# Moving one gather tile in every six packed rounds from the Pool queue to per-row DMAs issued by the scalar engine

A Trainium2 kernel in raw Bass, reviewed for correctness before it was run.

## The reference

~~~python
import numpy as np
import jax
import jax.numpy as jnp
def _softmax(x, axis=-1):
    return jax.nn.softmax(x, axis=axis)
def _gelu(x):
    return jax.nn.gelu(x, approximate=True)
def _silu(x):
    return jax.nn.silu(x)
def _sigmoid(x):
    return jax.nn.sigmoid(x)
def _layernorm(x, axis=-1, eps=1e-05):
    m = jnp.mean(x, axis=axis, keepdims=True)
    v = jnp.var(x, axis=axis, keepdims=True)
    return (x - m) / jnp.sqrt(v + eps)
def _scatter_add(tgt, idx, src, axis=0):
    return tgt.at[idx].add(src)
def _segment_sum(src, seg, n):
    return jax.ops.segment_sum(src, seg, n)
kernel_name = 'mk_gnn_resnorm_d1_gnn_r8_119b18'
def setup_inputs(seed: int=0):
    np.random.seed(seed)
    _w = jnp.asarray
    def _rec_inputs():
        import jax
        import jax.numpy as jnp
        _gk = jax.random.key(seed)
        x = -0.0003713 + 1 * jax.random.normal(jax.random.fold_in(_gk, 1), (12500, 128), jnp.float32)
        _s = jax.random.randint(jax.random.fold_in(_gk, 2), (100000,), 0, 12500, jnp.int32)
        _d = jax.random.randint(jax.random.fold_in(_gk, 3), (100000,), 0, 12500, jnp.int32)
        _loop = jnp.arange(12500, dtype=jnp.int32)
        src = jnp.concatenate([_s, _d, _loop])
        dst = jnp.concatenate([_d, _s, _loop])
        _o = jnp.argsort(dst, stable=True)
        src = src[_o]
        dst = dst[_o]
        edge_type_8 = jax.random.randint(jax.random.fold_in(_gk, 12), (212500,), 0, 8, jnp.int32)
        return (x, src, dst, edge_type_8)
    x, src, dst, edge_type_8 = _rec_inputs()
    def _L0_gnn_setup():
        import jax, jax.numpy as jnp
        import numpy as np
        N_NODES = 12500
        N_EDGES = 75000
        HID = 128
        N_ETYPES = 8
        key = jax.random.key(seed)
        ks = jax.random.split(key, 10)
        s = 1.0 / np.sqrt(HID)
        return {'h': jax.random.normal(ks[0], (N_NODES, HID), dtype=jnp.float32), 'edge_index': jax.random.randint(ks[1], (2, N_EDGES), 0, N_NODES, dtype=jnp.int64), 'edge_type': jax.random.randint(ks[2], (N_EDGES,), 0, N_ETYPES, dtype=jnp.int64), 'message_W': jax.random.uniform(ks[3], (N_ETYPES, HID, HID), jnp.float32, -s, s), 'message_b': jax.random.uniform(ks[4], (N_ETYPES, HID), jnp.float32, -s, s), 'gru_w_ih': jax.random.uniform(ks[5], (3 * HID, HID), jnp.float32, -s, s), 'gru_w_hh': jax.random.uniform(ks[6], (3 * HID, HID), jnp.float32, -s, s), 'gru_b_ih': jax.random.uniform(ks[7], (3 * HID,), jnp.float32, -s, s), 'gru_b_hh': jax.random.uniform(ks[8], (3 * HID,), jnp.float32, -s, s)}
    _L0_gnn_all = _L0_gnn_setup()
    _L0_gnn_in = {k: v for k, v in _L0_gnn_all.items() if k in ('message_W', 'message_b', 'gru_w_ih', 'gru_w_hh', 'gru_b_ih', 'gru_b_hh')}
    del _L0_gnn_all
    return {'x': x, 'src': src, 'dst': dst, 'edge_type_8': edge_type_8, 'L0_gnn_message_W': _L0_gnn_in['message_W'], 'L0_gnn_message_b': _L0_gnn_in['message_b'], 'L0_gnn_gru_w_ih': _L0_gnn_in['gru_w_ih'], 'L0_gnn_gru_w_hh': _L0_gnn_in['gru_w_hh'], 'L0_gnn_gru_b_ih': _L0_gnn_in['gru_b_ih'], 'L0_gnn_gru_b_hh': _L0_gnn_in['gru_b_hh']}
def reference(x, src, dst, edge_type_8, L0_gnn_message_W, L0_gnn_message_b, L0_gnn_gru_w_ih, L0_gnn_gru_w_hh, L0_gnn_gru_b_ih, L0_gnn_gru_b_hh):
    import jax
    import jax.numpy as jnp
    def _L0_gnn_ref(h, edge_index, edge_type, message_W, message_b, gru_w_ih, gru_w_hh, gru_b_ih, gru_b_hh):
        import jax, jax.numpy as jnp
        import numpy as np
        N_NODES = 12500
        N_EDGES = 75000
        HID = 128
        N_ETYPES = 8
        num_nodes = h.shape[0]
        src, dst = (edge_index[0], edge_index[1])
        all_msgs = jnp.einsum('nh,thd->ntd', h, message_W) + message_b
        msg = all_msgs[src, edge_type]
        messages = jax.ops.segment_sum(msg, dst, num_segments=num_nodes)
        gi = messages @ gru_w_ih.T + gru_b_ih
        gh = h @ gru_w_hh.T + gru_b_hh
        i_r, i_z, i_n = jnp.split(gi, 3, axis=-1)
        h_r, h_z, h_n = jnp.split(gh, 3, axis=-1)
        r = jax.nn.sigmoid(i_r + h_r)
        z = jax.nn.sigmoid(i_z + h_z)
        n = jnp.tanh(i_n + r * h_n)
        return (1.0 - z) * n + z * h
    edge_index = jnp.stack([src, dst])
    x = _layernorm(x + _L0_gnn_ref(x, edge_index, edge_type_8, L0_gnn_message_W, L0_gnn_message_b, L0_gnn_gru_w_ih, L0_gnn_gru_w_hh, L0_gnn_gru_b_ih, L0_gnn_gru_b_hh), axis=-1)
    return x
_drawn_inputs = setup_inputs
def setup_inputs(seed=0):
    import zlib
    import numpy as np
    out = dict(_drawn_inputs(seed))
    spreads = {}
    factors = {'L0_gnn_gru_b_ih': 4.308, 'L0_gnn_gru_b_hh': 5.666}
    for name, (base, spread) in spreads.items():
        noise = np.random.default_rng([zlib.crc32(name.encode()), seed]).standard_normal(out[name].shape)
        drawn = base * np.exp(spread * noise) if base else spread * noise
        out[name] = jnp.asarray(drawn.astype(out[name].dtype))
    for name, factor in factors.items():
        out[name] = (out[name] * factor).astype(out[name].dtype)
    return out
~~~

## The kernel before

This version passed the check below.

Parts that the change does not touch are left out, as marked.

~~~python
from contextlib import ExitStack
import concourse.bass as bass
from concourse import mybir
P = 128
F32 = mybir.dt.float32
BF16 = mybir.dt.bfloat16
I32 = mybir.dt.int32
ALU = mybir.AluOpType
ACT = mybir.ActivationFunctionType
AX = mybir.AxisListType.X
EPS = 1e-5
NEWTON = 3
def gnn_kernel(nc, x, src, dst, etype, w_msg, b_msg, w_ih, w_hh, b_ih, b_hh, out):
    ds = bass.ds
    NODES, HID = x.shape
    EDGES = src.shape[0]
    TYPES = w_msg.shape[0]
    NODE_TILES = -(-NODES // P)
    NODE_LAST = NODES - (NODE_TILES - 1) * P
    GATE = 3 * HID
    SPAN = 16
    CODES = SPAN * TYPES
    WINDOW = 64
    LAG = 2
    EARLY = 11
    EARLY_GROUPS = (6, 6, 5)
    EARLY_START = (0, 6, 12)
    EARLY_ROUND = 17
    EARLY_TILES = EARLY * EARLY_ROUND
    EARLY_EDGES = EARLY_TILES * P
    ROW_TILES = 12
    ROW_EDGES = 1625
    ROW_SLOTS = ROW_TILES * P
    ROWS = -(-(EDGES - EARLY_EDGES) // ROW_EDGES)
    ROW_REST = EDGES - EARLY_EDGES - (ROWS - 1) * ROW_EDGES
    PACKED_TILES = ROWS * ROW_TILES
    GROUPS = (6, 5, 5)
    START = (0, 6, 11)
    ROUND = 16
    LAST_TILES = -(-ROW_REST // P)
    USED_TILES = (ROWS - 1) * ROW_TILES + LAST_TILES
    ROUNDS = EARLY + USED_TILES // ROUND
    PACKED_COLS = (ROUNDS - EARLY + 1) * ROUND
    TILES = EARLY_TILES + PACKED_COLS
    LAST = ROUNDS - 1
    COLUMN = EARLY_TILES - EARLY * ROUND
    SPARE_TILE = USED_TILES - 1
    SPARE_COL = EARLY_TILES + SPARE_TILE
    SPARE_SLOT = ROUND
    LAST_WINDOW_TILE = SPARE_TILE - GROUPS[2]
    LAST_ROW, LAST_ROW_SLOT = divmod(LAST_WINDOW_TILE, ROW_TILES)
    assert PACKED_TILES <= PACKED_COLS and SPARE_TILE == (ROUNDS - EARLY) * ROUND and LAST == NODE_TILES - 1 and HID == P
    assert GROUPS[1] < EARLY_GROUPS[1] and SPARE_SLOT < EARLY_ROUND and ROWS == LAST_ROW + 2 and LAST_ROW_SLOT * P >= 512
    LAST_BOUND = -1000.0 * (NODES + LAST_ROW) + LAST * P
    SAMPLE = 16
    REACH = (P + SPAN + SAMPLE) // SAMPLE
    GROUP_REACH = ((EARLY_GROUPS[0] - 1) * P + WINDOW - SPAN + SAMPLE) // SAMPLE
    SAMPLES = ROW_EDGES // SAMPLE + 1
    PART = ROW_EDGES + 2
    WIDE = (SAMPLES - 1 + GROUP_REACH) * SAMPLE + 1
    OVER = WIDE - ROW_EDGES
    LOOPS_MAX = 127
    STAGES = 7
    SRC_BITS, TYPE_BITS, NEXT_BITS = 14, 3, 4
    SHIFT = SRC_BITS + TYPE_BITS + NEXT_BITS
    assert NODES <= 1 << SRC_BITS and LOOPS_MAX < 1 << STAGES and OVER <= ROW_EDGES
    PIECE = ROW_EDGES // 6
    LOOSE = 96
    BLOCKS = -(-EDGES // (P * P))
    EDGE_TILES = -(-EDGES // P)
    FULL = EDGES // P - (BLOCKS - 1) * P
    REST = EDGES % P
    PAD_ROW = NODES + P
    ACC_ROWS = (NODE_TILES + 1) * P
    assert PAD_ROW < ACC_ROWS and NODES + WINDOW <= ACC_ROWS
    LOTS = (0, 36 * P, 57 * P, 78 * P, ACC_ROWS)
    N_MESSAGES_ZERO = 4
    PARTS = 3
    APPLIED = 3 * WINDOW
    TURNED = APPLIED + HID
    TYPE_ROW = 2 * TYPES
    NO_LOOP = float(TYPES)
    acc = nc.dram_tensor("message_rows", (ACC_ROWS, HID), F32, kind="Internal").ap()
    ctx = ExitStack()
    with ctx:
        def sb(name, shape, dt=F32):
            return ctx.enter_context(nc.sbuf_tensor(name, shape, dt))
        def pb(name):
            return ctx.enter_context(nc.psum_tensor(name, [P, 512], F32))
        def sem(name):
            return ctx.enter_context(nc.semaphore(name))
# ... lines 92 to 130 left out
        N_BAD = 20
# ... lines 132 to 159 left out
        messages_T = sb("messages_T", [P, ACC_ROWS])
        rows = sb("rows", [P, EARLY_ROUND, HID])
        rows_second = kinds_T[:, EARLY_TILES:TILES, :].rearrange("p t a -> p (t a)")[:, 0:EARLY_ROUND * HID].rearrange(
            "p (k d) -> p k d", d=HID)
        THIRD = ACC_ROWS - EARLY_ROUND * P
        assert THIRD >= LOTS[3]
        rows_third = messages_T[:, THIRD:ACC_ROWS].rearrange("p (k d) -> p k d", d=HID)
        b_wide = rows_second[:, 0:TYPES, :].rearrange("p t d -> p (t d)")
        node_mask = [sb(f"node_mask{c}", [P, n, WINDOW], BF16) for c, n in enumerate(EARLY_GROUPS)]
        type_mask = [sb(f"type_mask{c}", [P, n, P], BF16) for c, n in enumerate(EARLY_GROUPS)]
        onehot = [sb(f"onehot{c}", [P, n, CODES]) for c, n in enumerate(EARLY_GROUPS)]
        counts = sb("counts", [P, 3, WINDOW])
        loops = sb("loops", [1, P], BF16)
        END_COLS = WINDOW + HID
        last_sums = messages_T[:, 0:TYPES * END_COLS].rearrange("p (t n) -> p t n", t=TYPES)
        last_x_turned = messages_T[:, TYPES * END_COLS:TYPES * END_COLS + P]
        last_x_tile = messages_T[:, TYPES * END_COLS + P:TYPES * END_COLS + P + HID]
        last_messages = messages_T[:, LAST * P:(LAST + 1) * P]
        assert TYPES * END_COLS + P + HID <= (EARLY + 4) * P
        def sets(name, cols, dt=F32):
            return [sb(f"{name}{s}", [P, cols], dt) for s in range(2)]
        x_next = sb("x_next", [P, HID])
        x_turned = sb("x_turned", [P, P])
        x_T = sb("x_T", [P, P])
        messages = sb("messages", [P, P])
        x_tile = sets("x_tile", HID)
        out_tile = sets("out_tile", HID)
        t_y = sets("t_y", HID)
        rz = sets("rz", 2 * HID)
# ... lines 189 to 200 left out
        G_COLS = BLOCKS * P
# ... lines 202 to 249 left out
        bias_split = sem("bias_split")
        bias_in = sem("bias_in")
        banks_zero = sem("banks_zero")
        messages_zero = sem("messages_zero")
# ... lines 254 to 256 left out
        bad_ready = sem("bad_ready")
        bad_summed = sem("bad_summed")
        fits_ready = sem("fits_ready")
        carried = sem("carried")
        loops_zero = sem("loops_zero")
        rel_words_ready = sem("rel_words_ready")
        fields_ready = sem("fields_ready")
        fields_turned = sem("fields_turned")
        fields_copied = sem("fields_copied")
        tiles_first_ready = sem("tiles_first_ready")
        tiles_first_in = sem("tiles_first_in")
        packed_code_ready = sem("packed_code_ready")
        packed_offset_ready = sem("packed_offset_ready")
        offset_spread = sem("offset_spread")
        offset_added = sem("offset_added")
        gathered = [sem(f"gathered{c}") for c in range(3)]
        gathered_ahead = [sem(f"gathered_ahead{c}") for c in range(3)]
        gathered_last = [sem(f"gathered_last{k}") for k in range(ROUND + 1)]
        masks_ready = [sem(f"masks_ready{c}") for c in range(3)]
        onehot_ready = [sem(f"onehot_ready{c}") for c in range(3)]
        tiles_done = [sem(f"tiles_done{c}") for c in range(3)]
        sums_read = [sem(f"sums_read{c}") for c in range(3)]
        sums_copied = [sem(f"sums_copied{c}") for c in range(3)]
# ... lines 280 to 335 left out
        N_FILLED = 3
        ROOT_STEPS = 3 + 2 * NEWTON
        PACK = ("rise", "differ", "first", "keep", "wrong", "worst", "shift", "next", "kinds", "low", "word",
                *(f"{name}{b}" for b in range(STAGES) for name in ("moves", "moved")),
                "src", "type", "next_kind", "shifts", "rel")
        AT = {name: 6 * (n + 1) for n, name in enumerate(PACK)}
        N_CONSTS = 7
        N_ZEROED = 9
        DST_DMAS, ROW_DMAS, N_WEIGHTS = 7, 4, 7
        N_TURNED = 4
        FIELDS = 4
        CHUNKS = ROW_TILES // 4
        FIELD_STEPS = {(EARLY - 3 + n // 6, n // 2 % 3): (n, n + 1) for n in range(0, 12, 2)}
        G_TURNS = [(a, b0, min(4, BLOCKS - b0)) for a in range(3) for b0 in range(0, BLOCKS, 4)]
        offset_lots = [(row, a, min(row.shape[1], SPARE_TILE + 1 - a))
                       for row, a in ((gate_bias, 0), (bias_rest, 512), (bi_row, 1024))]
        assert offset_lots[-1][1] + offset_lots[-1][2] == SPARE_TILE + 1
        def load_flag(engine):
            engine.wait_ge(fits_ready, 1)
            return nc.values_load(fits[0:1, 0:1], engines=[engine.engine], min_val=0, max_val=1,
                                  skip_runtime_bounds_check_because="it is a product of comparisons")
        def early(r):
            return isinstance(r, int) and r < EARLY
        def groups(r):
            if early(r):
                return tuple((c, EARLY_GROUPS[c], EARLY_START[c]) for c in range(3))
            return tuple((c, GROUPS[c], START[c]) for c in range(3))
        def column(r, start):
            return r * EARLY_ROUND + start if early(r) else r * ROUND + (COLUMN + start)
        def packed(r, start):
            return r * ROUND + (start - EARLY * ROUND)
        def since(r, first):
            return not isinstance(r, int) or r >= first
        def of(j):
            return int(isinstance(j, int) and j == NODE_TILES - 1)
        def each_round(engine, body, packed_body):
            for r in range(EARLY + 1):
                body(r)
            with engine.Fori(EARLY + 1, LAST) as r:
                packed_body(r)
        def each_node_tile(engine, body):
            body(0)
            with engine.Fori(1, NODE_TILES) as j:
# ... lines 379 to 388 left out
        def rz_done(j):
            alone = NODE_TILES - 2
            return j + 1 + alone if isinstance(j, int) and j >= alone else (j + 1) * 2
        def wait_used(engine, semaphore, count):
            if not (isinstance(count, int) and count == 0):
                engine.wait_ge(semaphore, count)
        @block.sync
        def _(sp):
# ... lines 397 to 434 left out
            sp.wait_ge(zeroed, N_ZEROED)
            sp.dma_start(w_ih_rows[:, :, :], w_ih.rearrange("(a p) h -> p a h", p=P)).then_inc(weights_in, 16)
            sp.dma_start(w_hh_rows[:, :, :], w_hh.rearrange("(a p) h -> p a h", p=P)).then_inc(weights_in, 16)
            sp.dma_start(w_type[:, :, :], w_msg.rearrange("t h d -> h t d")).then_inc(weights_in, 16)
# ... lines 439 to 442 left out
            def load_x(j, n=P):
                wait_used(sp, xt_ready, j)
                sp.dma_start(x_next[0:n, :], x[ds(j * P, n), :]).then_inc(x_in, 16)
            def load_x_tile(j, n=P):
                wait_used(sp, out_ready, j)
                sp.dma_start(x_tile[0][0:n, :], x[ds(j * P, n), :]).then_inc(x_tile_in, 16)
            def load_bias():
                sp.wait_ge(bias_split, 1)
                for n in range(PARTS):
                    sp.dma_start(bias_parts[n:n + 1, :], bias_part[n][0:1, :]).then_inc(bias_in, 16)
            def store_out(j, n=P, s=0):
                sp.wait_ge(out_ready, j + 1)
                sp.dma_start(out[ds(j * P, n), :], out_tile[s][0:n, :]).then_inc(out_stored, 16)
            def round_(r):
                load_x(r)
                store_out(r - LAG - 1)
                load_x_tile(r - LAG)
            flag = load_flag(sp)
            with sp.If(flag):
                last = NODE_TILES - 1
                load_x(0)
                load_x_tile(0)
                sp.dma_start(x_tile[1][0:NODE_LAST, :], x[last * P:NODES, :]).then_inc(last_x_tile_in, 16)
                load_bias()
                load_x(1)
                sp.wait_ge(packing, AT["next"])
                with nc.allow_non_contiguous_dma(reason="the kind of the edge that follows the early ones"):
                    sp.dma_start(kinds_T[P - 1:P, EARLY_TILES - 1, 1:2], moves_f[0:1, 0:1]).then_inc(carried, 16)
                load_x(2)
                for r in range(LAG + 1, EARLY - 1):
                    round_(r)
                sp.wait_ge(tiles_first_ready, 1)
                sp.wait_ge(fields_turned, CHUNKS)
                sp.dma_start(first_packed[0:1, 0:PACKED_TILES].rearrange("o (r k) -> o r k", k=ROW_TILES),
                             row_tiles_first[0:ROWS, :]).then_inc(tiles_first_in, 16)
                sp.wait_ge(fields_turned, FIELDS * CHUNKS)
                sp.dma_start(loops_words.rearrange("o (p c) -> o p c", c=WINDOW),
                             zeros_f[0:ACC_ROWS // 2 // WINDOW, 0:WINDOW]).then_inc(loops_zero, 16)
                for r in range(EARLY - 1, EARLY + 1):
                    round_(r)
                for r in range(EARLY + 1, LAST):
                    round_(r)
                load_x(last, NODE_LAST)
                store_out(last - LAG - 1)
                load_x_tile(last - LAG)
                sp.dma_start(last_x_tile, x[(last - 1) * P:last * P, :]).then_inc(last_x_tile_in, 16)
                store_out(last - LAG)
                store_out(last - 1)
                store_out(last, NODE_LAST, 1)
                sp.wait_ge(out_stored, 16 * NODE_TILES)
            with sp.Else():
                def load_blocks(a, values):
# ... lines 495 to 507 left out
                def load_acc(j):
                    wait_used(sp, g_acc_copied, j)
                    sp.dma_start(g_acc[:, :], acc[ds(j * P, P), :]).then_inc(g_acc_in, 16)
                def finish(j, n=P):
                    load_x(j, n)
# ... lines 513 to 522 left out
        def _(pool):
# ... lines 524 to 527 left out
            nc.gpsimd.iota(row_bound[:], pattern=[[4 * P // ROUND, 3]], base=P * (EARLY - LAG + 1),
                           channel_multiplier=ROW_TILES * P // ROUND).then_inc(consts, 1)
            nc.gpsimd.iota(spare_i[:], pattern=[[0, 1]], base=NODES, channel_multiplier=1).then_inc(consts, 1)
            pool.wait_ge(consts, 6)
            nc.gpsimd.affine_select(out=ident[:], in_=ident[:], compare_op=ALU.not_equal, fill=1.0, base=0,
                                    pattern=[[-1, P]], channel_multiplier=1)
# ... lines 534 to 540 left out
            def gather_early(r, c, n, start):
                if r >= 3:
                    pool.wait_ge(tiles_done[c], 1 if r == 3 else r)
                if r == 2:
                    pool.wait_ge(gathered_ahead[c], n * 16)
                for k in range(start, start + n):
                    column = r * EARLY_ROUND + k
                    gather((rows, rows_second, rows_third)[r if r < 3 else 0][:, k, :], src_T[:, column:column + 1],
                           (gathered_ahead if r in (1, 2) else gathered)[c])
            def gather_packed(r):
                for c, n, start in groups(r):
                    pool.wait_ge(tiles_done[c], r)
                    for k in range(start, start + n):
                        a = column(r, k)
                        gather(rows[:, k, :], src_T[:, a:a + 1], gathered_last[k] if r == LAST else gathered[c])
            pool.wait_ge(first_index_in, 16)
            gather(rows[:, 0, :], first_index[:, 0:1], gathered[0])
            pool.wait_ge(src_ready, 1)
            for c, n, start in groups(0):
                gather_early(0, c, n - (c == 0), start + (c == 0))
            pool.wait_ge(src_ready, 2)
            for c, n, start in groups(1):
                gather_early(1, c, n, start)
            flag = load_flag(pool)
            with pool.If(flag):
                pool.wait_ge(src_ready, 3)
                for r in range(2, EARLY):
                    for c, n, start in groups(r):
                        gather_early(r, c, n, start)
                pool.wait_ge(fields_copied, CHUNKS)
                for r in range(EARLY, ROUNDS):
                    gather_packed(r)
                pool.wait_ge(tiles_done[2], EARLY)
                gather(rows[:, SPARE_SLOT, :], src_T[:, SPARE_COL:SPARE_COL + 1], gathered_last[SPARE_SLOT])
            with pool.Else():
                pool.wait_ge(messages_zero, N_MESSAGES_ZERO)
                nc.gpsimd.dma_start(acc.rearrange("(p r) d -> p (r d)", p=P), messages_T[:, :]).then_inc(g_added, 16)
                pool.wait_ge(g_added, 16)
                with pool.Fori(1, EDGE_TILES + 1) as due:
                    pool.wait_ge(fits_ready, 1)
                    pool.wait_ge(g_idx_ready, due)
                    nc.gpsimd.indirect_dma_start(
                        out=g_rows[:, :], out_offset=None, in_=x[:, :],
                        in_offset=bass.IndirectOffsetOnAxis(ap=g_idx[:, 0:1], axis=0),
                    ).then_inc(g_gathered, 16)
                    pool.wait_ge(fits_ready, 1)
                    pool.wait_ge(g_sum_copied, due)
                    nc.gpsimd.indirect_dma_start(
                        out=acc[:, :], out_offset=bass.IndirectOffsetOnAxis(ap=g_row[:, 0:1], axis=0),
                        in_=g_sum[:, :], in_offset=None, compute_op=ALU.add,
                    ).then_inc(g_added, 16)
                    pool.wait_ge(g_added, (due + 1) * 16)
        @block.scalar
        def _(act):
# ... lines 595 to 635 left out
            def copy_sums(r, c):
                act.wait_ge(tiles_done[c], r + 1)
                wait_used(act, applied, r)
                last_window = isinstance(r, int) and r == LAST and c == 2
# ... lines 640 to 673 left out
            def copy_loops(r):
                act.wait_ge(loops_added, r - (EARLY - 2))
                if since(r, EARLY + 1):
                    act.wait_ge(spread_done, r - EARLY)
                copy(loops[:, :], loops_T[:, ds((r - 1) * P, P)]).then_inc(loops_ready, 1)
            def copy_messages(j, nodes_added):
                act.wait_ge(*nodes_added)
                wait_used(act, gates_ready, j)
                copy(messages[:, :], messages_T[:, ds(j * P, P)]).then_inc(messages_ready, 1)
            def finish_rz(j):
                s = of(j)
                act.wait_ge(gates_ready, j + 1)
                if not s:
                    wait_used(act, zd_ready, j)
                if isinstance(j, int) and j >= NODE_TILES - 2:
# ... lines 689 to 692 left out
            def finish_n(j):
                s = of(j)
                act.wait_ge(pre_ready, j + 1)
                if not s:
                    wait_used(act, h_ready, j)
                nc.scalar.activation(update_room(j)[1][:, :], t_pre[s][:, :], ACT.Tanh).then_inc(n_ready, 1)
            def fields_as_floats(r):
                for n, name in ((0, "src"), (2, "type"), (3, "next_kind")):
                    act.wait_ge(packing, AT[name])
                    copy(part(n).bitcast(F32)[:, 0:ROW_SLOTS], part(n)[:, 0:ROW_SLOTS]).then_inc(fields_ready, 1)
            def copy_field(n):
                field, chunk = divmod(n, CHUNKS)
                END = EARLY_TILES + PACKED_TILES
                act.wait_ge(fields_turned, n + 1)
                to = (src_T[:, EARLY_TILES:END], rel_T[:, EARLY_TILES:END],
                      kinds_T[:, EARLY_TILES:END, 0], kinds_T[:, EARLY_TILES:END, 1])[field]
                copy(to.rearrange("p (r k) -> p k r", k=ROW_TILES)[:, 4 * chunk:4 * chunk + 4, :],
                     turn[:, 0:4 * ROWS].rearrange("p (k r) -> p k r", k=4)).then_inc(fields_copied, 1)
            def round_(r):
                if since(r, LAG + 1):
                    finish_rz(r - LAG - 1)
# ... lines 714 to 718 left out
                if isinstance(r, int) and r == 4:
                    zero_lot(len(LOTS) - 2)
                if isinstance(r, int) and r == EARLY - 3:
                    fields_as_floats(r)
                for c, _, _ in groups(r):
                    copy_sums(r, c)
                    for n in FIELD_STEPS.get((r, c), ()) if isinstance(r, int) else ():
                        copy_field(n)
                    if c == 0 and since(r, EARLY):
                        copy_loops(r)
                    if c == 1 and since(r, LAG) and not since(r, EARLY + 1):
                        copy_messages(r - LAG, (added, r))
            def packed_round(r):
                finish_rz(r - LAG - 1)
                copy_x_T(r - LAG)
                finish_n(r - LAG - 1)
                for c in range(3):
                    act.wait_ge(tiles_done[c], r + 1)
                    if c == 0:
                        copy_counts(r)
                    copy_sums(r, c)
                    if c == 1:
                        copy_loops(r)
            def last_round():
                r = LAST
                finish_rz(r - LAG - 1)
                copy_x_T(r - LAG)
                finish_n(r - LAG - 1)
                copy_counts(r)
                copy_sums(r, 0)
                copy_loops(r)
                act.wait_ge(xt_ready, r + 1)
                copy(last_x_turned, xt).then_inc(x_turned_ready, 1)
# ... lines 752 to 757 left out
                copy_sums(r, 2)
                finish_rz(r - 1)
                finish_n(r - 1)
                finish_rz(r)
                finish_n(r)
            flag = load_flag(act)
            with act.If(flag):
                act.wait_ge(turned_copied, N_TURNED)
                zero_counts().then_inc(banks_zero, 1)
                each_round(act, round_, packed_round)
                last_round()
            with act.Else():
                zero_lot(len(LOTS) - 2)
                for n, (a, b0, nb) in enumerate(G_TURNS):
                    if b0 == 0:
                        act.wait_ge(g_raw_in, 48 * (a + 1))
                        copy(g_raw_f[:, :], work[:, 3 * G_COLS:4 * G_COLS]).then_inc(g_raw_f_ready, 1)
                    act.wait_ge(g_turned, n + 1)
                    copy((g_src_T, g_type_T, g_dst_T)[a][:, b0 * P:(b0 + nb) * P],
                         agg[n % 3][:, 0:nb * P]).then_inc(g_turned_copied, 1)
                with act.Fori(0, EDGE_TILES) as i:
                    act.wait_ge(g_xt_ready, i + 1)
                    copy(g_rows_T[:, :], agg[0][:, 0:P]).then_inc(g_xt_copied, 1)
                    act.wait_ge(g_sum_ready, i + 1)
                    copy(g_sum[:, :], msg[:, 0:HID]).then_inc(g_sum_copied, 1)
                with act.Fori(0, NODE_TILES) as j:
                    act.wait_ge(g_acc_turned, j + 1)
                    copy(messages_T[:, ds(j * P, P)], agg[0][:, 0:P]).then_inc(g_acc_copied, 1)
                def finish(j):
                    act.wait_ge(xt_ready, j + 1)
# ... lines 788 to 794 left out
        def _(dve):
            steps = [0]
            def step(ins):
                steps[0] += 1
                ins.then_inc(prep, 1)
# ... lines 800 to 810 left out
            def pack_slots(name, make):
                pack(name, make, ROW_SLOTS, ROW_SLOTS // 6)
            nc.vector.memset(work[LOOSE:ROWS, ROW_REST:WIDE], NODES).then_inc(filled, 1)
            for values in (src_row, type_row):
                nc.vector.memset(values[LOOSE:ROWS, ROW_REST:PART], 0).then_inc(filled, 1)
# ... lines 816 to 827 left out
            step(nc.vector.memset(rows012[:], 0.0))
            nc.vector.memset(rows012[0:PARTS, :], 1.0).then_inc(zeroed, 1)
            step(nc.vector.memset(extremes[:], 0.0))
            nc.vector.memset(x_tile[1][:, :], 0.0).then_inc(zeroed, 1)
# ... lines 832 to 943 left out
            def make_onehot(r, c):
                n, start = (EARLY_GROUPS[c], EARLY_START[c]) if early(r) else (GROUPS[c], START[c])
                wait_used(dve, tiles_done[c], r)
                nc.vector.tensor_tensor(
                    onehot[c][:, 0:n, :], code_T[:, ds(column(r, start), n)].unsqueeze(2).broadcast_to([P, n, CODES]),
# ... lines 949 to 989 left out
            def make_messages(j, due):
# ... lines 991 to 993 left out
                nc.vector.tensor_tensor(messages[:, :], messages_T[:, ds(j * P, P)], msg[:, APPLIED:TURNED],
                                        ALU.add).then_inc(messages_ready, 1)
            def newton_start(j, step):
                s = of(j)
                if step == 0:
# ... lines 999 to 1002 left out
                return nc.vector.tensor_scalar(rstd[s][:, :].bitcast(I32), half_bits[s][:, :], -1.0,
                                               float(0x5F3759DF - (1 << 22) - (1 << 31)), ALU.mult, ALU.add)
            def newton_step(j, step):
                s = of(j)
                if step == 0:
# ... lines 1008 to 1113 left out
            def number_packed():
# ... lines 1115 to 1131 left out
                for row, a, n in offset_lots:
                    nc.vector.tensor_copy(row[0:1, 0:n], offset_packed[0:1, a:a + n]).then_inc(packed_offset_ready, 1)
                dve.wait_ge(packed_code_ready, 1)
                for lot, (_, a, n) in enumerate(offset_lots):
                    cols = slice(EARLY_TILES + a, EARLY_TILES + a + n)
                    dve.wait_ge(offset_spread, lot + 1)
                    nc.vector.tensor_tensor(rel_T[:, cols], rel_T[:, cols], turn[:, 0:n], ALU.add).then_inc(offset_added, 1)
                dve.wait_ge(offset_added, len(offset_lots))
            def mark_last_tile():
                cols, k = slice(SPARE_COL, SPARE_COL + 1), GROUPS[1]
# ... lines 1142 to 1147 left out
                nc.vector.tensor_tensor(
# ... lines 1149 to 1151 left out
                    ALU.is_equal).then_inc(last_tile_ready, 1)
                dve.wait_ge(tiles_done[1], EARLY)
                nc.vector.tensor_tensor(
                    onehot[1][:, k:k + 1, :], code_T[:, cols].unsqueeze(2).broadcast_to([P, 1, CODES]),
                    codes[:, 0:CODES].unsqueeze(1).broadcast_to([P, 1, CODES]), ALU.is_equal).then_inc(last_tile_ready, 1)
            def prepare(r):
# ... lines 1158 to 1171 left out
                elif r == EARLY - 1:
                    number_packed()
            def round_(r):
                make_onehot(r, 1)
                make_onehot(r, 2)
# ... lines 1177 to 1195 left out
                if isinstance(r, int) and r == EARLY:
                    mark_last_tile()
                    dve.wait_ge(messages_zero, N_MESSAGES_ZERO)
            def packed_round(r):
                make_onehot(r, 1)
                make_onehot(r, 2)
# ... lines 1202 to 1254 left out
            with dve.Else():
                dve.wait_ge(type_in, ROW_DMAS * 16)
                for a, value in enumerate((0, 0, PAD_ROW)):
                    if a > 0:
                        dve.wait_ge(g_turned_copied, a * (len(G_TURNS) // 3))
                    nc.vector.memset(g_raw[:, BLOCKS - 1, :], value).then_inc(g_pad, 1)
                for c in range(2):
                    dve.wait_ge(gathered_ahead[c], EARLY_GROUPS[c] * 16)
                nc.vector.memset(b_wide[:, :], 0.0).then_inc(g_bias_zero, 1)
                split_bias()
                dve.wait_ge(codes_ready, 1)
                dve.wait_ge(g_turned_copied, len(G_TURNS))
                STEPS = 6 + TYPES
                with dve.Fori(0, EDGE_TILES) as i:
# ... lines 1269 to 1273 left out
                    dve.wait_ge(g_added, (i + 1) * 16)
                    nc.vector.tensor_copy(g_idx[:, :], g_src_T[:, ds(i, 1)]).then_inc(g_idx_ready, 1)
                    g(nc.vector.tensor_copy(g_col[:, :], g_dst_T[:, ds(i, 1)]))
                    nc.vector.tensor_copy(g_wide[:, :], g_col[:, 0:1].broadcast_to([P, P])).then_inc(g_wide_ready, 1)
# ... lines 1278 to 1302 left out
        def _(pe):
# ... lines 1304 to 1348 left out
            def count_tiles(r, offs):
                if r == 0:
                    pe.wait_ge(banks_zero, 1)
                for c, n, start in groups(r):
                    pe.wait_ge(masks_ready[c], r + 1)
                    for k in range(n):
                        if early(r):
                            last = nc.tensor.matmul(cnt[:, ds(offs[c][k] + c * WINDOW, SPAN)], type_mask[c][:, k, :],
                                                    node_mask[c][:, k, 0:SPAN], start=False, stop=True, skip_group_check=True)
                        else:
                            last = nc.tensor.matmul(cnt[:, c * WINDOW:(c + 1) * WINDOW], type_mask[c][:, k, :],
                                                    node_mask[c][:, k, :], start=k == 0, stop=True, skip_group_check=True)
                if isinstance(r, int) and r == LAST:
                    pe.wait_ge(last_tile_ready, 2)
                    last = nc.tensor.matmul(cnt[:, 2 * WINDOW:3 * WINDOW], type_mask[1][:, GROUPS[1], :],
                                            node_mask[1][:, GROUPS[1], :], start=False, stop=True, skip_group_check=True)
                last.then_inc(counted, 1)
            def landed(r, c):
                if r < EARLY:
                    return max(1, r - 1) * EARLY_GROUPS[c]
                return (EARLY - 2) * EARLY_GROUPS[c] + (r - EARLY + 1) * GROUPS[c]
            def sum_tiles(r, c, offs):
                _, n, start = groups(r)[c]
                if r > 0:
                    pe.wait_ge(sums_copied[c], r)
                pe.wait_ge(onehot_ready[c], r + 1)
                ahead = isinstance(r, int) and r in (1, 2)
                place = (rows, rows_second, rows_third)[r] if ahead else rows
                if ahead:
                    pe.wait_ge(gathered_ahead[c], r * n * 16)
                elif r < LAST:
                    pe.wait_ge(gathered[c], landed(r, c) * 16)
                for k in range(n):
                    if r == LAST:
                        pe.wait_ge(gathered_last[start + k], 16)
                    last = nc.tensor.matmul(agg[c][:, ds(offs[c][k] * TYPES, CODES)],
                                            place[:, start + k, :],
                                            onehot[c][:, k, :], start=False, stop=True, skip_group_check=True)
                if isinstance(r, int) and r == LAST and c == 2:
                    pe.wait_ge(last_tile_ready, 3)
                    pe.wait_ge(gathered_last[SPARE_SLOT], 16)
                    last = nc.tensor.matmul(agg[2][:, ds(offs[3][0] * TYPES, CODES)], rows[:, SPARE_SLOT, :],
                                            onehot[1][:, GROUPS[1], :], start=False, stop=True, skip_group_check=True)
                last.then_inc(tiles_done[c], 1)
            def wait_loops(r):
                pe.wait_ge(loop_x_ready, r - (EARLY - 1))
                if since(r, EARLY + 1):
                    pe.wait_ge(messages_ready, r - 1)
            def apply_weights(r):
                loops_too = since(r, EARLY)
                pe.wait_ge(sums_copied[2], r + 1)
                if r < EARLY or r == LAST - 1:
                    pe.wait_ge(counts_copied, r + 1)
                if loops_too:
# ... lines 1403 to 1415 left out
            def spread_loops(r):
                pe.wait_ge(loops_ready, r - (EARLY - 1))
                if isinstance(r, int) and r == EARLY:
                    pe.wait_ge(codes_ready, 2)
                    pe.wait_ge(offset_added, len(offset_lots))
                    pe.wait_ge(fields_copied, FIELDS * CHUNKS)
                elif r >= LAST:
                    pe.wait_ge(loop_x_ready, r - EARLY)
                nc.tensor.matmul(turn[:, 0:P], spread[:, :], loops[:, :], start=True, stop=True).then_inc(spread_done, 1)
            def gates_from_x(j):
# ... lines 1426 to 1430 left out
                else:
                    wait_used(pe, y_ready, j)
                    if isinstance(j, int) and j == 0:
                        pe.wait_ge(bias_in, PARTS * 16)
                nc.tensor.matmul(bank[:, :], rows012[:, :], bias_parts[:, :], start=True, stop=False)
                if not (isinstance(j, int) and j == LAST):
# ... lines 1437 to 1445 left out
            def turn_field(n):
# ... lines 1447 to 1449 left out
                else:
                    pe.wait_ge(fields_ready, (1, 0, 2, 3)[field])
                wait_used(pe, fields_copied, n)
                words = (src_words, rel_words, type_words, next_words)[field]
# ... lines 1454 to 1457 left out
            def spread_offsets():
                for lot, (row, _, n) in enumerate(offset_lots):
                    pe.wait_ge(packed_offset_ready, 5 + lot)
                    wait_used(pe, offset_added, lot)
                    nc.tensor.matmul(turn[:, 0:n], ones[0:1, :], row[0:1, 0:n], start=True, stop=True).then_inc(offset_spread, 1)
            def packed_round(r):
                offs = offsets(r)
                turn_x(r - 1)
# ... lines 1466 to 1472 left out
                gates_from_messages(r - LAG)
            def round_(r):
                offs = offsets(r)
                if since(r, 1):
# ... lines 1477 to 1533 left out
            with pe.Else():
                for n, (a, b0, nb) in enumerate(G_TURNS):
# ... lines 1536 to 1542 left out
                    last.then_inc(g_turned, 1)
                pe.wait_ge(g_turned_copied, len(G_TURNS))
                pe.wait_ge(g_bias_in, 16)
                with pe.Fori(0, EDGE_TILES) as i:
# ... lines 1547 to 1572 left out
_INS = ['x', 'src', 'dst', 'edge_type_8', 'L0_gnn_message_W', 'L0_gnn_message_b', 'L0_gnn_gru_w_ih',
        'L0_gnn_gru_w_hh', 'L0_gnn_gru_b_ih', 'L0_gnn_gru_b_hh']
def kernel(**inputs):
# ... lines 1576 to 1581 left out
    for name in _INS:
        a = _np.ascontiguousarray(inputs[name])
        arrays[f"in_{name}_dram"] = a
        args.append(nc.dram_tensor(f"in_{name}_dram", a.shape, _mybir.dt.from_np(a.dtype), kind="ExternalInput").ap())
    args.append(nc.dram_tensor("out_dram", arrays["in_x_dram"].shape, _mybir.dt.float32, kind="ExternalOutput").ap())
# ... lines 1587 to 1590 left out
~~~

## The change

The Pool queue's indirect gathers limit the packed rounds, so every sixth round leaves its last tile out of the Pool queue and has its 128 rows of `x` fetched by plain DMAs from the scalar engine. The row numbers of those tiles are kept as integers in the dead `w_ih_rows`. The sync engine brings them, one tile ahead, into a two-slot index row in the dead `bias_part[0]`. The scalar engine loads 16 or 8 numbers at a time into registers and fills `rows[:, SPARE_SLOT, :]` over six rounds. The tensor engine then takes that slot in place of the missing one.

~~~diff
--- before.py
+++ after.py
@@ -52,8 +52,15 @@
     assert PACKED_TILES <= PACKED_COLS and SPARE_TILE == (ROUNDS - EARLY) * ROUND and LAST == NODE_TILES - 1 and HID == P
     assert GROUPS[1] < EARLY_GROUPS[1] and SPARE_SLOT < EARLY_ROUND and ROWS == LAST_ROW + 2 and LAST_ROW_SLOT * P >= 512
     LAST_BOUND = -1000.0 * (NODES + LAST_ROW) + LAST * P
     SAMPLE = 16
+    FETCH_EVERY = 6
+    FETCH_AHEAD, FETCH_BEHIND = 16, 8
+    FETCH_ROUNDS = tuple(range(EARLY + FETCH_EVERY, LAST, FETCH_EVERY))
+    FETCH_SLOT = (ROUND - 1) % ROW_TILES
+    FETCH_STEP = FETCH_EVERY * ROUND // ROW_TILES
+    FETCH_TILE = GROUPS[2] - 1
+    assert FETCH_EVERY * ROUND % ROW_TILES == 0 and (FETCH_EVERY - 1) * (FETCH_AHEAD + FETCH_BEHIND) + FETCH_BEHIND == P
     REACH = (P + SPAN + SAMPLE) // SAMPLE
     GROUP_REACH = ((EARLY_GROUPS[0] - 1) * P + WINDOW - SPAN + SAMPLE) // SAMPLE
     SAMPLES = ROW_EDGES // SAMPLE + 1
     PART = ROW_EDGES + 2
@@ -175,8 +182,10 @@
         last_x_turned = messages_T[:, TYPES * END_COLS:TYPES * END_COLS + P]
         last_x_tile = messages_T[:, TYPES * END_COLS + P:TYPES * END_COLS + P + HID]
         last_messages = messages_T[:, LAST * P:(LAST + 1) * P]
         assert TYPES * END_COLS + P + HID <= (EARLY + 4) * P
+        fetch_src = w_ih_rows[:, 0, :].bitcast(I32)
+        fetch_index = bias_part[0][0:1, :].bitcast(I32).rearrange("o (s e) -> o s e", e=P)
         def sets(name, cols, dt=F32):
             return [sb(f"{name}{s}", [P, cols], dt) for s in range(2)]
         x_next = sb("x_next", [P, HID])
         x_turned = sb("x_turned", [P, P])
@@ -262,8 +271,11 @@
         rel_words_ready = sem("rel_words_ready")
         fields_ready = sem("fields_ready")
         fields_turned = sem("fields_turned")
         fields_copied = sem("fields_copied")
+        fetch_src_ready = sem("fetch_src_ready")
+        fetch_index_in = sem("fetch_index_in")
+        fetched = [sem(f"fetched{s}") for s in range(2)]
         tiles_first_ready = sem("tiles_first_ready")
         tiles_first_in = sem("tiles_first_in")
         packed_code_ready = sem("packed_code_ready")
         packed_offset_ready = sem("packed_offset_ready")
@@ -349,8 +361,10 @@
         G_TURNS = [(a, b0, min(4, BLOCKS - b0)) for a in range(3) for b0 in range(0, BLOCKS, 4)]
         offset_lots = [(row, a, min(row.shape[1], SPARE_TILE + 1 - a))
                        for row, a in ((gate_bias, 0), (bias_rest, 512), (bi_row, 1024))]
         assert offset_lots[-1][1] + offset_lots[-1][2] == SPARE_TILE + 1
+        def fetches(r):
+            return isinstance(r, int) and r in FETCH_ROUNDS
         def load_flag(engine):
             engine.wait_ge(fits_ready, 1)
             return nc.values_load(fits[0:1, 0:1], engines=[engine.engine], min_val=0, max_val=1,
                                   skip_runtime_bounds_check_because="it is a product of comparisons")
@@ -452,8 +466,11 @@
                     sp.dma_start(bias_parts[n:n + 1, :], bias_part[n][0:1, :]).then_inc(bias_in, 16)
             def store_out(j, n=P, s=0):
                 sp.wait_ge(out_ready, j + 1)
                 sp.dma_start(out[ds(j * P, n), :], out_tile[s][0:n, :]).then_inc(out_stored, 16)
+            def load_fetch_index(m):
+                row = (m + 1) * FETCH_STEP + 1
+                sp.dma_start(fetch_index[0:1, m % 2, :], fetch_src[row:row + 1, :]).then_inc(fetch_index_in, 16)
             def round_(r):
                 load_x(r)
                 store_out(r - LAG - 1)
                 load_x_tile(r - LAG)
@@ -479,10 +496,18 @@
                 sp.dma_start(loops_words.rearrange("o (p c) -> o p c", c=WINDOW),
                              zeros_f[0:ACC_ROWS // 2 // WINDOW, 0:WINDOW]).then_inc(loops_zero, 16)
                 for r in range(EARLY - 1, EARLY + 1):
                     round_(r)
+                sp.wait_ge(fetch_src_ready, 1)
+                sp.wait_ge(bias_in, PARTS * 16)
+                for m in range(2):
+                    load_fetch_index(m)
                 for r in range(EARLY + 1, LAST):
                     round_(r)
+                    m = (r - EARLY) // FETCH_EVERY + 1
+                    if fetches(r - 1) and m < len(FETCH_ROUNDS):
+                        sp.wait_ge(tiles_done[2], r)
+                        load_fetch_index(m)
                 load_x(last, NODE_LAST)
                 store_out(last - LAG - 1)
                 load_x_tile(last - LAG)
                 sp.dma_start(last_x_tile, x[(last - 1) * P:last * P, :]).then_inc(last_x_tile_in, 16)
@@ -549,9 +574,9 @@
                            (gathered_ahead if r in (1, 2) else gathered)[c])
             def gather_packed(r):
                 for c, n, start in groups(r):
                     pool.wait_ge(tiles_done[c], r)
-                    for k in range(start, start + n):
+                    for k in range(start, start + n - (c == 2 and fetches(r))):
                         a = column(r, k)
                         gather(rows[:, k, :], src_T[:, a:a + 1], gathered_last[k] if r == LAST else gathered[c])
             pool.wait_ge(first_index_in, 16)
             gather(rows[:, 0, :], first_index[:, 0:1], gathered[0])
@@ -569,9 +594,9 @@
                         gather_early(r, c, n, start)
                 pool.wait_ge(fields_copied, CHUNKS)
                 for r in range(EARLY, ROUNDS):
                     gather_packed(r)
-                pool.wait_ge(tiles_done[2], EARLY)
+                pool.wait_ge(tiles_done[2], FETCH_ROUNDS[-1] + 1)
                 gather(rows[:, SPARE_SLOT, :], src_T[:, SPARE_COL:SPARE_COL + 1], gathered_last[SPARE_SLOT])
             with pool.Else():
                 pool.wait_ge(messages_zero, N_MESSAGES_ZERO)
                 nc.gpsimd.dma_start(acc.rearrange("(p r) d -> p (r d)", p=P), messages_T[:, :]).then_inc(g_added, 16)
@@ -699,8 +724,11 @@
             def fields_as_floats(r):
                 for n, name in ((0, "src"), (2, "type"), (3, "next_kind")):
                     act.wait_ge(packing, AT[name])
                     copy(part(n).bitcast(F32)[:, 0:ROW_SLOTS], part(n)[:, 0:ROW_SLOTS]).then_inc(fields_ready, 1)
+                    if n == 0:
+                        act.wait_ge(fields_ready, 1)
+                        copy(fetch_src[0:ROWS, :], src_words[:, FETCH_SLOT * P:(FETCH_SLOT + 1) * P]).then_inc(fetch_src_ready, 1)
             def copy_field(n):
                 field, chunk = divmod(n, CHUNKS)
                 END = EARLY_TILES + PACKED_TILES
                 act.wait_ge(fields_turned, n + 1)
@@ -727,19 +755,34 @@
                     if c == 0 and since(r, EARLY):
                         copy_loops(r)
                     if c == 1 and since(r, LAG) and not since(r, EARLY + 1):
                         copy_messages(r - LAG, (added, r))
+            def fetch_rows(r, behind):
+                m, step = divmod(r - EARLY - 1, FETCH_EVERY)
+                if m >= len(FETCH_ROUNDS) or behind and fetches(r):
+                    return
+                a = step * (FETCH_AHEAD + FETCH_BEHIND) + behind * FETCH_AHEAD
+                n = min(FETCH_BEHIND if behind else FETCH_AHEAD, P - a)
+                if step == 0 and not behind:
+                    act.wait_ge(fetch_index_in, (m + 1) * 16)
+                _, numbers = nc.values_load_multi_w_load_instructions(
+                    fetch_index[0:1, m % 2, a:a + n], engines=[act.engine], min_val=0, max_val=NODES - 1,
+                    skip_runtime_bounds_check_because="row numbers, as the gathers take them")
+                for p, number in enumerate(numbers, a):
+                    act.dma_start(rows[p:p + 1, SPARE_SLOT, :], x[ds(number, 1), :]).then_inc(fetched[m % 2], 16)
             def packed_round(r):
                 finish_rz(r - LAG - 1)
                 copy_x_T(r - LAG)
                 finish_n(r - LAG - 1)
+                fetch_rows(r, 0)
                 for c in range(3):
                     act.wait_ge(tiles_done[c], r + 1)
                     if c == 0:
                         copy_counts(r)
                     copy_sums(r, c)
                     if c == 1:
                         copy_loops(r)
+                        fetch_rows(r, 1)
             def last_round():
                 r = LAST
                 finish_rz(r - LAG - 1)
                 copy_x_T(r - LAG)
@@ -763,9 +806,12 @@
             flag = load_flag(act)
             with act.If(flag):
                 act.wait_ge(turned_copied, N_TURNED)
                 zero_counts().then_inc(banks_zero, 1)
-                each_round(act, round_, packed_round)
+                for r in range(EARLY + 1):
+                    round_(r)
+                for r in range(EARLY + 1, LAST):
+                    packed_round(r)
                 last_round()
             with act.Else():
                 zero_lot(len(LOTS) - 2)
                 for n, (a, b0, nb) in enumerate(G_TURNS):
@@ -1365,9 +1411,10 @@
                 last.then_inc(counted, 1)
             def landed(r, c):
                 if r < EARLY:
                     return max(1, r - 1) * EARLY_GROUPS[c]
-                return (EARLY - 2) * EARLY_GROUPS[c] + (r - EARLY + 1) * GROUPS[c]
+                left_out = (r - EARLY) // FETCH_EVERY if c == 2 else 0
+                return (EARLY - 2) * EARLY_GROUPS[c] + (r - EARLY + 1) * GROUPS[c] - left_out
             def sum_tiles(r, c, offs):
                 _, n, start = groups(r)[c]
                 if r > 0:
                     pe.wait_ge(sums_copied[c], r)
@@ -1380,10 +1427,14 @@
                     pe.wait_ge(gathered[c], landed(r, c) * 16)
                 for k in range(n):
                     if r == LAST:
                         pe.wait_ge(gathered_last[start + k], 16)
+                    slot = start + k
+                    if fetches(r) and c == 2 and k == FETCH_TILE:
+                        m, slot = (r - EARLY) // FETCH_EVERY - 1, SPARE_SLOT
+                        pe.wait_ge(fetched[m % 2], (m // 2 + 1) * P * 16)
                     last = nc.tensor.matmul(agg[c][:, ds(offs[c][k] * TYPES, CODES)],
-                                            place[:, start + k, :],
+                                            place[:, slot, :],
                                             onehot[c][:, k, :], start=False, stop=True, skip_group_check=True)
                 if isinstance(r, int) and r == LAST and c == 2:
                     pe.wait_ge(last_tile_ready, 3)
                     pe.wait_ge(gathered_last[SPARE_SLOT], 16)
~~~

## The check

The check is the build for the chip, then a run in the instruction-level simulator with its race detector on. The run must end, and the outputs must be finite and agree with the reference within bounds. The ways it can end:

A. it passes
B. a data race: two accesses to the same memory (SBUF, PSUM or DRAM) that nothing orders, a PSUM bank conflict among them
C. a semaphore race: a wait that different increments can meet, or an increment or clear that is not ordered with a wait and can change what the wait sees
D. deadlock or hang: instructions wait on each other for ever, whether the build finds the cycle, the simulator stops, or the run times out
E. NaN or inf turns up in an output or on the way
F. wrong values: finite, but they differ from the reference by more than the check allows
G. a read of memory that was never written or still holds another tile's data, or an access out of bounds
H. the build refuses the kernel: no space, an operand or instruction that the hardware rules do not allow, or a check of the builder such as low-precision accumulation
I. the chip stops the program with an error

## The review, before the run

**Sizes.** NODE_TILES = 98, ROWS = 117, ROUNDS = 98, LAST = 97, SPARE_SLOT = 16. FETCH_ROUNDS is 17, 23, …, 95, which is 14 rounds.

**Which tile (safe).** The tile left out is packed tile 96(m+1)+15. That is row 8(m+1)+1, slot tile 3, matching `row = (m + 1) * FETCH_STEP + 1` and FETCH_SLOT = 3. The largest row is 113, below 117. Partition p takes word 384+p, the same order as the turned `src_T`.

**Row count (safe).** Steps 0 to 4 fetch 24 rows each. Step 5 fetches `min(16, 8)` = 8, and its second call returns. The total is 128. At r = 96, m is 14 and the function returns.

**Gather counts (safe).** `left_out` is 0 through round 16, 1 from 17, 2 from 23 and 14 from 95, the number of gathers Pool has skipped by then.

**`rows[:, SPARE_SLOT, :]` (safe).**
- The first fetch, in round 12, follows the scalar wait on `tiles_done[2]` for round 11, past the early use of slot 16.
- Fetch m+1 starts a round after the scalar wait `tiles_done[2] >= r + 1` of fetch round m.
- The spare gather now waits for 96.

**`fetched[m % 2]` (safe).** Each use adds 128·16 = 2048, and the tensor engine waits for `(m // 2 + 1) * P * 16`, at most 14336. The next set on that semaphore cannot start before this wait has passed.

**`fetch_src` (probably safe).** It is written in round 8, after `turned_copied`, and the same-engine read after the in-place conversion has `act.wait_ge(fields_ready, 1)`. Sync waits for `fetch_src_ready`. No other late user of `w_ih_rows` is shown.

**`fetch_index` storage (safe).** `sp.wait_ge(bias_in, PARTS * 16)` protects the bias copies. Slot m%2 is rewritten only after `tiles_done[2] >= r`. That needs all of the older tile's DMAs, and so its register loads.

**Deadlock.** Index 0 is issued after sync round 11, which needs `out_ready` 9. The scalar engine waits for it in round 12, after `finish_n(9)`. Output 8 should not need scalar work from beyond that point. Later indices are issued about six rounds early.

**Unrolling and registers.** `packed_round` now sees integers from 12 to 96, and the visible `since` and `isinstance` tests keep their meaning. Sixteen live registers plus address arithmetic is a small build risk.

**Least trusted: `fetch_index_in`.** Sync issues two index DMAs back to back in `for m in range(2): load_fetch_index(m)`. Both add 16 to this one semaphore, with no wait between them. The scalar engine then does `act.wait_ge(fetch_index_in, (m + 1) * 16)`, which for m = 0 is 16, while both may be in flight. The 16 can come from DMA 1, or from a mixture of both, before index row 0 has landed.

A common issuing queue does not help. The Trainium skill's DMA page says that completion is not FIFO per issuing engine, and that two in-flight DMAs on one semaphore can satisfy the first one's count early.

The later loads are not ordered with the waits either. Index 2 is issued once `tiles_done[2]` reaches 18. The scalar wait for 32, meant for index 1, follows its own wait for that same value. Nothing orders that wait with DMA 2's increment.

The older code avoids this pattern. Pool holds round 2 back with `pool.wait_ge(gathered_ahead[c], n * 16)`, though round 2 has its own buffer. The last round has one `gathered_last` semaphore per gather. `bias_in` is waited on only as a total. The new `fetched` is split in two, but `fetch_index_in` is not. A detector of ambiguous waits should object at the first scalar wait. The remaining doubt is whether it treats plain DMAs of one sync queue as ordered.

Chances: A 0.25, B 0.06, C 0.54, D 0.04, E 0.01, F 0.02, G 0.02, H 0.05, I 0.01.

Forecast: C

## The result

The version failed with a semaphore race.

~~~text
SemaphoreRace: Activation (I-6296) waits for semaphore $140 fetch_index_in >= 16, which can be met by SP (I-163) (incremented it to 16) and also by SP (I-164) (incremented it to 32): on hardware the wait may pass after either.
~~~

## The repair

A later version passed the same check. Against the failing version:

~~~diff
--- before.py
+++ after.py
@@ -267,19 +267,19 @@
         bad_summed = sem("bad_summed")
         fits_ready = sem("fits_ready")
         carried = sem("carried")
         loops_zero = sem("loops_zero")
         rel_words_ready = sem("rel_words_ready")
         fields_ready = sem("fields_ready")
         fields_turned = sem("fields_turned")
         fields_copied = sem("fields_copied")
         fetch_src_ready = sem("fetch_src_ready")
-        fetch_index_in = sem("fetch_index_in")
+        fetch_index_in = [sem(f"fetch_index_in{s}") for s in range(2)]
         fetched = [sem(f"fetched{s}") for s in range(2)]
         tiles_first_ready = sem("tiles_first_ready")
         tiles_first_in = sem("tiles_first_in")
         packed_code_ready = sem("packed_code_ready")
         packed_offset_ready = sem("packed_offset_ready")
         offset_spread = sem("offset_spread")
         offset_added = sem("offset_added")
         gathered = [sem(f"gathered{c}") for c in range(3)]
         gathered_ahead = [sem(f"gathered_ahead{c}") for c in range(3)]
@@ -463,19 +463,19 @@
             def load_bias():
                 sp.wait_ge(bias_split, 1)
                 for n in range(PARTS):
                     sp.dma_start(bias_parts[n:n + 1, :], bias_part[n][0:1, :]).then_inc(bias_in, 16)
             def store_out(j, n=P, s=0):
                 sp.wait_ge(out_ready, j + 1)
                 sp.dma_start(out[ds(j * P, n), :], out_tile[s][0:n, :]).then_inc(out_stored, 16)
             def load_fetch_index(m):
                 row = (m + 1) * FETCH_STEP + 1
-                sp.dma_start(fetch_index[0:1, m % 2, :], fetch_src[row:row + 1, :]).then_inc(fetch_index_in, 16)
+                sp.dma_start(fetch_index[0:1, m % 2, :], fetch_src[row:row + 1, :]).then_inc(fetch_index_in[m % 2], 16)
             def round_(r):
                 load_x(r)
                 store_out(r - LAG - 1)
                 load_x_tile(r - LAG)
             flag = load_flag(sp)
             with sp.If(flag):
                 last = NODE_TILES - 1
                 load_x(0)
                 load_x_tile(0)
@@ -757,19 +757,19 @@
                     if c == 1 and since(r, LAG) and not since(r, EARLY + 1):
                         copy_messages(r - LAG, (added, r))
             def fetch_rows(r, behind):
                 m, step = divmod(r - EARLY - 1, FETCH_EVERY)
                 if m >= len(FETCH_ROUNDS) or behind and fetches(r):
                     return
                 a = step * (FETCH_AHEAD + FETCH_BEHIND) + behind * FETCH_AHEAD
                 n = min(FETCH_BEHIND if behind else FETCH_AHEAD, P - a)
                 if step == 0 and not behind:
-                    act.wait_ge(fetch_index_in, (m + 1) * 16)
+                    act.wait_ge(fetch_index_in[m % 2], (m // 2 + 1) * 16)
                 _, numbers = nc.values_load_multi_w_load_instructions(
                     fetch_index[0:1, m % 2, a:a + n], engines=[act.engine], min_val=0, max_val=NODES - 1,
                     skip_runtime_bounds_check_because="row numbers, as the gathers take them")
                 for p, number in enumerate(numbers, a):
                     act.dma_start(rows[p:p + 1, SPARE_SLOT, :], x[ds(number, 1), :]).then_inc(fetched[m % 2], 16)
             def packed_round(r):
                 finish_rz(r - LAG - 1)
                 copy_x_T(r - LAG)
                 finish_n(r - LAG - 1)
~~~

## Why

**The fault.** The index loads are two DMAs ahead of their reader on one semaphore. After its round 11, the sync engine runs

`for m in range(2):`
`    load_fetch_index(m)`

with no wait between the two trips. Each trip ends in `.then_inc(fetch_index_in, 16)`. The DMAs write different slots, `fetch_index[0:1, m % 2, :]`, so the memory is kept apart, but the count is common.

The scalar engine's first use is in round 12 (EARLY + 1). There `divmod(r - EARLY - 1, FETCH_EVERY)` gives m = 0, step 0, and the line `act.wait_ge(fetch_index_in, (m + 1) * 16)` waits for 16. It means "index 0 has landed". At that moment index 1 may also be in flight, and its increments count just as well.

The tool's message says this. I-163 "incremented it to 16" and I-164 "incremented it to 32", both are SP instructions, and nothing orders the second increment after the wait. These values fit the first two increments of this semaphore, the loads for m = 0 and m = 1.

**The later trips have the same shape.** Index 2 is issued after `sp.wait_ge(tiles_done[2], r)` with r = 18. The scalar engine has passed `act.wait_ge(tiles_done[c], r + 1)` for round 17, also the value 18, when it reaches the wait for 32 in round 18. So index 2's increment to 48 and the wait for 32 both follow the same event, and neither follows the other. This repeats up to m = 12. Only the last wait, 224 for m = 13, needs every increment. The tool reported only the first wait, so the later ones are counted from the code, and whether it would report them is not shown. Whether a wait placed only between the first two DMAs would be enough is not shown (not run).

**The repair.** It makes `fetch_index_in` a list of two semaphores, has the DMA add to `fetch_index_in[m % 2]`, and has the scalar engine wait for `(m // 2 + 1) * 16` on the same one. All three hunks belong to the cure, and none of them does anything else.

It is a cure, because on each semaphore at most one increment is now outstanding at a wait:

- Indices 0 and 1 go to different semaphores, and each first wait is for 16.
- Index 2 adds to semaphore 0 only after `tiles_done[2]` reaches 18, when round 17's tiles have been summed.
- The last matmul of group 2 in that round waited for `fetched[0]` at 2048, which needs all 128 row DMAs of m = 0.
- The scalar engine issued those DMAs after its wait for 16 on semaphore 0. So index 2's increment cannot meet that wait.
- The same chain runs for every later m and m + 2. Seven loads per semaphore bring each to 112, the largest value waited for.

The slots were already reused under this order. The repair gives the counts the same spacing as the buffers.

**Not settled.** No run shows the values that a too-early wait would have let through. The later version passed with only these lines different from the failing one, so nothing else in the change stands in the way of the check.

## On a chip

The fault can do harm on a chip. The Trainium skill's page "DMA: Bandwidth & Descriptors" says that the up to 16 engines of a DMA count up independently and that two DMAs in flight on one semaphore can satisfy the first one's count early, so the scalar engine could load leftover bits of `bias_part[0]` as row numbers, with the runtime bounds check skipped. That rests on the page and the code; no chip run is shown.

## The review in hindsight

The review forecast C and named the semaphore and the wait that the tool reported. The deciding step was to ask of `act.wait_ge(fetch_index_in, (m + 1) * 16)` at m = 0 which increments could be in flight. `for m in range(2): load_fetch_index(m)` gave two, with no wait between them. It refused to take one sync queue as an order, and it compared the line with the neighbouring code: `fetched` is split in two, and `bias_in` is waited on only as a total.

It also looked past the first trip, to index 2 and the wait for 32. The doubt it left on this point, whether the detector takes DMAs of one sync queue as ordered, is answered by the message: for this wait it did not.

## What to carry to other kernels

When loads are issued ahead of their reader, count the increments that can be outstanding at each wait, not only the buffers that are free. A wait for less than the sum of all increments that may have been issued on its semaphore by then does not say which of the DMAs landed, unless the uncounted ones were issued only after a wait that covers the counted ones; and issue from one queue does not order their completion. Use one semaphore per buffer slot, and check that the next increment on it follows the reader's wait through some chain of waits. Carry that check past the prologue, because the steady state can hold the same ambiguity where the tool reports only the first case.
